# A change to a kernel

A Trainium2 kernel in raw Bass. Each change is traced through the code before it is run; then its result is given, and at the end why.

## The inputs

From the reference program:

~~~python
kernel_name = 'mk_prb_d1_jaxref_r8_fd708a'
_drawn_inputs = setup_inputs
def setup_inputs(seed: int=0):
    np.random.seed(seed)
    _w = jnp.asarray
    def _L0_attn_setup():
        import jax, jax.numpy as jnp
        import numpy as np
        N_HEADS = 16
        LOCAL_WINDOW = 64
        ROPE_BASE = 10000.0
        def _rotate_half(x):
            x1 = x[..., 0::2]
            x2 = x[..., 1::2]
            return jnp.stack((-x2, x1), axis=-1).reshape(x.shape)
        def _rope_cache(T, hd, dtype):
            half = hd // 2
            inv_freq = 1.0 / ROPE_BASE ** (jnp.arange(half, dtype=dtype) / half)
            t = jnp.arange(T, dtype=dtype)
            freqs = t[:, None] * inv_freq[None, :]
            cos = jnp.repeat(jnp.cos(freqs), 2, axis=-1)
            sin = jnp.repeat(jnp.sin(freqs), 2, axis=-1)
            return (cos, sin)
        key = jax.random.key(seed)
        k1, k2, k3, k4 = jax.random.split(key, 4)
        B, T, C = (2, 256, 128)
        x = jax.random.normal(k1, (B, T, C), dtype=jnp.float32)
        Wqkv = jax.random.normal(k2, (3 * C, C), dtype=jnp.float32) * 0.02
        Wproj = jax.random.normal(k3, (C, C), dtype=jnp.float32) * 0.02
        bproj = jax.random.normal(k4, (C,), dtype=jnp.float32) * 0.02
        return {'x': x, 'Wqkv': Wqkv, 'Wproj': Wproj, 'bproj': bproj}
    _L0_attn_in = _L0_attn_setup()
    def _L0_ffn_setup():
        import jax, jax.numpy as jnp
        import numpy as np
        NUM_EXPERTS = 8
        TOP_K = 2
        D = 128
        H = 4 * D
        B, S = (4, 256)
        key = jax.random.key(seed)
        ks = jax.random.split(key, 8)
        s = 0.02
        return {'x': jax.random.normal(ks[0], (B, S, D), dtype=jnp.float32), 'gate_w': jax.random.normal(ks[1], (NUM_EXPERTS, D), dtype=jnp.float32) * s, 'gate_b': jnp.zeros((NUM_EXPERTS,), dtype=jnp.float32), 'w1': jax.random.normal(ks[2], (NUM_EXPERTS, D, H), dtype=jnp.float32) * s, 'b1': jnp.zeros((NUM_EXPERTS, H), dtype=jnp.float32), 'w2': jax.random.normal(ks[3], (NUM_EXPERTS, H, D), dtype=jnp.float32) * s, 'b2': jnp.zeros((NUM_EXPERTS, D), dtype=jnp.float32)}
    _L0_ffn_in = _L0_ffn_setup()
    _d = {'L0_attn_x': _L0_attn_in['x'], 'L0_attn_Wqkv': _L0_attn_in['Wqkv'], 'L0_attn_Wproj': _L0_attn_in['Wproj'], 'L0_attn_bproj': _L0_attn_in['bproj'], 'L0_ffn_gate_w': _L0_ffn_in['gate_w'], 'L0_ffn_gate_b': _L0_ffn_in['gate_b'], 'L0_ffn_w1': _L0_ffn_in['w1'], 'L0_ffn_b1': _L0_ffn_in['b1'], 'L0_ffn_w2': _L0_ffn_in['w2'], 'L0_ffn_b2': _L0_ffn_in['b2']}
    _x0 = _d['L0_attn_x']
    _d['L0_attn_x'] = jax.random.normal(jax.random.fold_in(jax.random.key(seed), 1), (32, 256, 128), dtype=_x0.dtype)
    del _x0
    return _d
def setup_inputs(seed=0):
    import zlib
    import numpy as np
    out = dict(_drawn_inputs(seed))
    spreads = {'L0_ffn_gate_b': (0.0, 0.1), 'L0_ffn_b1': (0.0, 0.48), 'L0_ffn_b2': (0.0, 0.1)}
    factors = {'L0_attn_Wqkv': 6.39, 'L0_attn_Wproj': 6.27, 'L0_attn_bproj': 2.773}
    for name, (base, spread) in spreads.items():
        noise = np.random.default_rng([zlib.crc32(name.encode()), seed]).standard_normal(out[name].shape)
        drawn = base * np.exp(spread * noise) if base else spread * noise
        out[name] = jnp.asarray(drawn.astype(out[name].dtype))
    for name, factor in factors.items():
        out[name] = (out[name] * factor).astype(out[name].dtype)
    return out
~~~

## The kernel

This version passes the check below. Parts that the changes do not touch are left out, as marked.

~~~python
import concourse.bass as bass
from concourse import mybir
from contextlib import ExitStack
NT = 64
NP = 32
NU = 4 * NP
NE = 8
SL = 256
NS = 64 + 7
CUT = 26
NW = 4
NV = 2
NQ = 4
GR = (0,) + tuple(range(4, NT + 1, 6))
BT = (0, 2) + tuple(range(4, NT + 1, 3))
NG = len(GR) - 1
NR = (0, 1, 2, 3, 4, 6, 9, 10, 11)
NB = len(BT) - 1
W = 132
ROW0 = 2 + NS * SL
CAP = 64 * 128 + SL
NF = 16
def halves(i):
    return 1 if i % 10 == 9 else 2
WE = 512 + 512 + 4 + 128
AHEAD = 10
FIRST = -22
FREE = 28
SOON = 12
ROUTE = 18
SPREAD = (1.0, 1.7, 2.6, 2.1)
def schedule():
    order = [("warm", 16), ("clear",)]
# ... lines 34 to 37 left out
    first = ((), (), (), (("yT", -7),))
    middle = ((("add", 20), ("out", -4), ("mput", 4), ("residual", -8)), (("hi", 19),),
              (("norm_y", -6), ("rest", 18), ("mget", 2), ("expand", 2)), (("rope", 21), ("mid", 17)))
    late = ((("turn_qk", 20), ("lo", 16), ("write", 16)), (("turn_o", -5), ("msplit", 7), ("write", 15)),
            (("qk", 22), ("turn_y", -6)), (("lo", 17), ("vload", 5), ("load", 13), ("proj", -7), ("turn_m", 5)))
    def norm_first(q):
        i, k = divmod(q - FIRST, 4)
        for n, what in ((2 * i + 2, ("", "xt", "vput", "")[k]), (2 * i + 3, ("", "", "", "xt")[k]),
                        (2 * i + 1, ("vput", "", "", "")[k])):
            if what and 2 <= n < NB:
                order.append((what, n))
    def norm_middle(q):
        if q - ROUTE in (7, 8):
            order.append(("route", q - ROUTE - 1))
        if ROUTE + 12 <= q < ROUTE + 21:
            order.append(("table", q - ROUTE - 12))
    def norm_late(q):
        i, k = divmod(q - FIRST, 4)
        for n, what in ((2 * i + 2, ("turn", "vg", "vstore", "")[k]), (2 * i + 3, ("", "", "turn", "vg")[k]),
                        (2 * i + 1, ("vstore", "", "", "")[k])):
            if what and 2 <= n < NB:
                order.append((what, n))
        d = q - FIRST
        some = [(3, d)] if d < 3 else [divmod(n, 3) for n in (2 * d + 6, 2 * d + 7) if n < 27]
        some += [(g, 8 - FIRST - 4 * (g - 1) + q) for g in (9, 10) if 6 <= FIRST + 4 * (g - 1) - q <= 8]
        for g, p in some:
            order.append(("stats", g, p))
            if p == 2 and g + 1 in NR:
                order.append(("norm", NR.index(g + 1) - 1))
        for g in range(2, NG):
            d = FIRST + 4 * (g - 1) - q
            order.extend(("apply", g, j) for j, at in enumerate((4, 3, 2, 2, 1, 0) if g > 2 else (4, 1, 1, 2, 1, 0)) if d == at)
        if -9 <= q < -9 + 2 * NQ:
            order.append(("ones", q + 9))
        if q - FIRST in (4, 5, 6):
            order.append(("bias", q - FIRST - 4))
        if q >= 1 and q % 3 == 1 and q // 3 <= 2 * NE:
            order.append(("pack", q // 3 // 2, q // 3 % 2))
        if q - ROUTE in (0, 1, 3, 4, 5, 6, 8, 9):
            order.append(("route", {0: 0, 1: 1, 3: 2, 4: 3, 5: 4, 6: 5, 8: 8, 9: 9}[q - ROUTE]))
        if q == ROUTE + 6 or q == ROUTE + 7:
            order.append(("count", q - ROUTE - 6))
        if q == ROUTE + 9:
            order.append(("clear_ends",))
    def put(stages, q):
        for what, d in stages[q % 4]:
            if what in ("lo", "write") and (d == (17 if what == "lo" else 16)) != ((q + d) // 4 < SOON):
                continue
            if 0 <= (q + d) // 4 < (FREE if what in ("turn_m", "mput", "mget") else NP):
                order.append((what, (q + d) // 4))
    def maxima(q):
        for what, d in (("mput", 5), ("turn_m", 6), ("mget", 3)):
            if (q + d) % 4 == 0 and FREE <= (q + d) // 4 < NP:
                order.append((what, (q + d) // 4))
    def pieces(k):
        return [k] if 0 <= k < 6 else [n for n in (2 * k - 6, 2 * k - 5) if n < NP] if k >= 6 else []
    moved, due = 0, 0.0
    routed = ROUTE + 10
    for q in range(FIRST, NU + 12):
# ... lines 97 to 116 left out
        if q < -AHEAD and (q - FIRST) % 2:
# ... lines 118 to 120 left out
        put(late, q)
# ... lines 122 to 131 left out
        due += SPREAD[q % 4] if q >= routed else 0
        while moved < 2 * NT and moved < due:
            order.append(("scatter", moved // 2, moved % 2, q + AHEAD + 1))
            moved += 1
# ... lines 136 to 145 left out
def attention_moe_kernel(nc, x, wqkv, wproj, bproj, gate_w, gate_b, w1, b1, w2, b2, cf, cb, out):
# ... lines 147 to 149 left out
    ALU = mybir.AluOpType
    ACT = mybir.ActivationFunctionType
    AX = mybir.AxisListType
    P = 128
    F = 512
    NEG = -3.0e38
    EPS = 1e-5
    SCALE = 8.0 ** -0.5
    ORDER = schedule()
    SC0, ST0 = 4 * CUT + 1 + AHEAD, 4 * CUT + 1
    TWO = NU - AHEAD
    Dst = [nc.dram_tensor(f"stack_{i}", (2, 6, P, 256), bf16).ap() for i in range(3)]
    Vd = nc.dram_tensor("values", (NT * P, P), f32).ap()
    Md = nc.dram_tensor("maxima", (2, 3 * 32, P), bf16).ap()
    Xs = nc.dram_tensor("slots_x", (NE * CAP + (NS - 64) * SL, W), f32).ap()
    Wd = nc.dram_tensor("experts", (NE, P, WE), f32).ap()
    b2d = nc.dram_tensor("bias_2", (NE, P), f32).ap()
    Ys = nc.dram_tensor("chosen_y", (ROW0 + 2 * NT * 128, P), f32).ap()
    ctx = ExitStack()
    with ctx:
        def sb(name, shape, dt=f32):
            return ctx.enter_context(nc.sbuf_tensor(name, shape, dt))
        xr = sb("xr", [P, NT, P])
        xflat = sb("xn", [P, NT * W])
        xn = xflat[:].rearrange("p (t c) -> p t c", c=W)
# ... lines 175 to 186 left out
        first8 = cf_s[:, 1152:1160]
        number = cf_s[:, 1160:1160 + NS]
        first_row = cf_s[:, 1160 + NS:1160 + NS + NT]
# ... lines 190 to 195 left out
        upper = cb_s[:, 512:640]
        onesb = cb_s[:, 640:768]
# ... lines 198 to 207 left out
        QK = sb("QK", [P, NQ, 2, 8 * 256], bf16)
        V = sb("V", [P, NV, 3, 8, 48])
        Vt = sb("Vt", [P, 2, 3 * P])
# ... lines 211 to 214 left out
        PT = sb("PT", [P, 2, 1024])
# ... lines 216 to 219 left out
        yT = sb("yT", [P, 256])
# ... lines 221 to 229 left out
        G = sb("G", [P, NT * NE])
        zer = sb("zer", [P, 2 * W])
        t1 = hb[:, 0, 0:2, :].rearrange("p a b -> p (a b)")
        t2 = hb[:, 0, 2:4, :].rearrange("p a b -> p (a b)")
        inc_ = Vt[:].rearrange("p a c -> p (a c)")[:, 0:F + NE]
        inc3 = inc_.rearrange("p (t e) -> p t e", e=NE)
        zerb = zer[:].bitcast(bf16)
        oh1 = hb[:, 1, 0:2, :].rearrange("p a b -> p (a b)")
        oh2 = hb[:, 1, 2:4, :].rearrange("p a b -> p (a b)")
        wv_f = PT[:, 1, 512:640]
        cb_f = hb[:, 1, :, :].rearrange("p a b -> p (a b)")[:, 0:768]
        Mb = sb("Mb", [P, NT * NE], bf16)
        m1 = sb("m1", [P, NT])
        m2 = sb("m2", [P, NT])
        ix = sb("ix", [P, 2, NT])
        pe_ = sb("pe_", [P, NT])
        pw = sb("pw", [P, 2, NT])
        pof = sb("pof", [P, 2, NT])
        pos = sb("pos", [P, 2, NT], i32)
# ... lines 249 to 251 left out
        ones8 = sb("ones8", [P, NT])
# ... lines 253 to 256 left out
        ends = sb("ends", [P, NE], i32)
# ... lines 258 to 260 left out
        ps = ctx.enter_context(nc.psum_tensor("ps", [P, 8, 512], f32))
        def semaphore(name):
            return ctx.enter_context(nc.semaphore(name))
        d_i, d_q, d_c, d_cb, d_k, d_z = (semaphore(n) for n in ("d_i", "d_q", "d_c", "d_cb", "d_k", "d_z"))
        d_vs = [semaphore(f"d_vs{i}") for i in range(2)]
        d_vl = [semaphore(f"d_vl{i}") for i in range(NV)]
        d_b2 = semaphore("d_b2")
        d_b, d_bt, e_bt, a_bt, v_wv = (semaphore(n) for n in ("d_b", "d_bt", "e_bias", "a_bias", "v_wv"))
        d_x = [semaphore(f"d_x{g}") for g in range(NG)]
        d_sc = [semaphore(f"d_sc{i}") for i in range(2)]
        d_w = [semaphore(f"d_w{i}") for i in range(3)]
        d_r = [semaphore(f"d_r{i}") for i in range(NQ)]
        d_m = [semaphore(f"d_m{i}") for i in range(2)]
        d_v = [semaphore(f"d_v{i}") for i in range(2)]
        d_e = [semaphore(f"d_e{i}") for i in range(4)]
        d_ew = [semaphore(f"d_ew{i}") for i in range(NW)]
        d_ey = [semaphore(f"d_ey{i}") for i in range(4)]
        d_g = [semaphore(f"d_g{i}") for i in range(NF)]
        d_o, d_one = semaphore("d_o"), semaphore("d_one")
        e_xt, e_vg, e_rt, e_qk, e_qt, e_sc, e_mt, e_st = (semaphore("e_" + n) for n in (
            "xt", "values", "route", "qk", "qkT", "scores", "maxT", "scoresT"))
        e_pv, e_ot, e_yt, e_pr, e_xs, e_up, e_dn = (semaphore("e_" + n) for n in (
            "pv", "outT", "yT", "proj", "slotT", "up", "down"))
        v_init, v_bst, v_stat, v_nrm, v_xn, v_gate, v_rt, v_rs = (semaphore("v_" + n) for n in (
            "init", "bnstats", "stat", "norm", "xn", "gate", "route", "slots"))
        v_rb, v_rc, v_rr, v_mx, v_ms, v_rd, v_ys, v_att = (semaphore("v_" + n) for n in (
            "rope_b", "rope", "rest", "max", "msplit", "recip", "y", "attention"))
        v_xs, v_to, v_wt, v_y, v_cmb, v_end, v_pos, v_tb = (semaphore("v_" + n) for n in (
            "slotT", "slot_row", "slot_weight", "expert", "combine", "last_slot", "position", "table"))
        a_xn, a_xt, a_px, a_vp, a_ve, a_hi, a_mid, a_mt = (semaphore("a_" + n) for n in (
            "xn", "xnT", "gate_exp", "values", "spread", "hi", "mid", "maxT"))
        a_exp, a_os, a_yt, a_gel = (semaphore("a_" + n) for n in ("exp", "out", "yT", "gelu"))
        p_init, p_cb, p_nrm, p_xn, p_lo, p_b, p_cmb, p_rt, p_row = (semaphore("p_" + n) for n in (
            "init", "const", "norm", "xn", "lo", "bias", "combine", "route", "row"))
        block = ctx.enter_context(nc.Block())
        LOADS_Q = 4 * 16
        LOADS_C = 16
        LOADS_K = 3 * 16
        PACKED = 16 * (2 * NE + 2)
        TABLE = 33
        PNRM = 14
        ON_POOL, ON_ACT = (0, 3, 4), (1, 2, 5)
# ... lines 303 to 307 left out
        def xn_ready(u):
            if u < GR[2]:
                return v_xn, u + 1
            g, j = divmod(u - GR[2], 6)
            return (p_xn, 3 * g + ON_POOL.index(j) + 1) if j in ON_POOL else (a_xn, 3 * g + ON_ACT.index(j) + 1)
        def factors(g):
            return max(i for i in range(len(NR)) if NR[i] <= g) - 1
        def bank(n):
            return (7, 4)[n] if n < 2 else 6 - n % 2
        def stb(u):
            return 0 if u >= TWO and (u - TWO) % 2 else 2
        def vy(i):
            return sum(1 + halves(u) for u in range(i))
        def dey(i):
            return sum(16 * halves(u) for u in range(i % 4, i, 4))
        def batch(u):
            return u // 2 if u < 4 else (u - 4) // 3 + 2
        def v3(t):
            return t[:].rearrange("p (t e) -> p t e", e=NE)
        def b64(ap):
            return ap.unsqueeze(1).broadcast_to((P, NT, NE))
        def b8(ap):
            return ap.unsqueeze(2).broadcast_to((P, NT, NE))
        def qk_rows(i, g, n, s, hh, c0, w):
            return QK[64 * g:64 * g + n, s, i, hh * 256 + c0:hh * 256 + c0 + w]
        @block.sync
        def _(e):
            for g in range(NG):
                e.dma_start(xr[:, GR[g]:GR[g + 1], :], xv[:, GR[g]:GR[g + 1], :]).then_inc(d_x[g], 16)
            for what, *a in ORDER:
                if what == "vstore":
# ... lines 339 to 442 left out
        def _(e):
            b4, b5, b6, b7 = [], [], [], []
            for what, *a in ORDER:
# ... lines 446 to 449 left out
                elif what == "turn":
                    n = a[0]
                    B = bank(n)
# ... lines 453 to 460 left out
                elif what == "vg":
                    n = a[0]
                    B = bank(n)
# ... lines 464 to 479 left out
                elif what == "bias" and a[0] == 0:
                    e.wait_ge(d_i, 16)
                    e.wait_ge(d_b, 16)
                    for sem, v in b4:
                        e.wait_ge(sem, v)
                    for c in range(4):
                        k = e.transpose(ps[:, 4, c * NE:(c + 1) * NE], b1r[:, c * P:(c + 1) * P], identf[0:NE, 0:NE])
                    k.then_inc(e_bt, 1)
                    b4 = [(a_bt, 1)]
                elif what == "count":
                    e.wait_ge(p_cb, 1)
                    e.wait_ge(p_rt, 6)
                    for sem, v in b5:
                        e.wait_ge(sem, v)
                    e.matmul(ps[:, 5, :], upper if a[0] else onesb, Mb[:], start=True, stop=True,
                             skip_group_check=True).then_inc(e_rt, 1)
                    b5 = [(v_rt, 11 if a[0] else 10)]
                elif what == "qk":
                    b = a[0]
                    for sem, v in b5:
                        e.wait_ge(sem, v)
                    e.wait_ge(a_xt, batch(2 * b + 1) + 1)
                    e.wait_ge(d_q, LOADS_Q)
# ... lines 503 to 542 left out
                elif what == "turn_m":
                    b = a[0]
                    for sem, v in b5:
                        e.wait_ge(sem, v)
                    e.wait_ge(v_ms, 2 * b + 2)
                    e.transpose(ps[0:96, 5, 0:64].bitcast(bf16), ms[:, b % 2, :], identb).then_inc(e_mt, 1)
                    b5 = [(a_mt, b + 1)]
                elif what == "scoresT":
                    b, t, c = a[0] // 4, a[0] // 2 % 2, a[0] % 2
                    s = b % NQ
                    B = stb(a[0])
# ... lines 554 to 670 left out
        def _(e):
            nrm = 0
            e.memset(zer[:], 0.0).then_inc(v_init, 1)
            for what, *a in ORDER:
# ... lines 675 to 720 left out
                elif what == "vput":
# ... lines 722 to 724 left out
                    e.tensor_tensor(G[:, u0 * NE:u1 * NE].rearrange("p (t e) -> p t e", e=NE),
                                    ps[:, bank(n), 0:(u1 - u0) * 136].rearrange("p (t e c) -> p t e c", c=17, e=NE)[
                                        :, :, :, 16], gb_s[:].unsqueeze(1).broadcast_to((P, u1 - u0, NE)),
                                    ALU.add).then_inc(v_gate, 1)
                elif what == "route":
                    part = a[0]
                    if part == 0:
                        e.wait_ge(v_gate, NB)
                        e.reduce_max(m1[:], v3(G), AX.X).then_inc(v_rt, 1)
                        e.wait_ge(v_rt, 1)
                        e.tensor_tensor(v3(t1), v3(G), b8(m1[:]), ALU.is_equal).then_inc(v_rt, 1)
                    elif part == 1:
                        e.wait_ge(p_rt, 1)
                        e.reduce_max(ix[:, 0, :], v3(t1), AX.X).then_inc(v_rt, 1)
                        e.wait_ge(v_rt, 3)
                        e.tensor_tensor(v3(oh1), b64(first8), b8(ix[:, 0, :]), ALU.is_equal).then_inc(v_rt, 1)
                    elif part == 2:
                        e.wait_ge(p_rt, 3)
                        e.reduce_max(m2[:], v3(t2), AX.X).then_inc(v_rt, 1)
                        e.wait_ge(v_rt, 5)
                        e.tensor_tensor(v3(t1), v3(t2), b8(m2[:]), ALU.is_equal).then_inc(v_rt, 1)
                    elif part == 3:
                        e.wait_ge(p_rt, 4)
                        e.reduce_max(ix[:, 1, :], v3(t1), AX.X).then_inc(v_rt, 1)
                        e.wait_ge(v_rt, 7)
                        e.tensor_tensor(v3(oh2), b64(first8), b8(ix[:, 1, :]), ALU.is_equal).then_inc(v_rt, 1)
                    elif part == 5:
                        e.wait_ge(p_rt, 7)
                        e.reciprocal(pw[:, 0, :], m1[:]).then_inc(v_rt, 1)
                    elif part == 6:
                        for i in range(2):
                            e.wait_ge(d_vs[i], 16 * (NB // 2))
                        e.wait_ge(p_init, 3)
                        e.tensor_scalar(inc3[:, 0, :], first8, -float(CAP), 8.0 * CAP, ALU.mult, ALU.add).then_inc(v_rs, 1)
                        e.wait_ge(e_rt, 1)
                        for ex in range(NE):
                            k = e.tensor_tensor_scan(inc3[:, 1:, ex], ones8[:], v3(ps[:, 5, :])[:, :, ex],
                                                     float(ex * CAP), ALU.mult, ALU.add)
                        k.then_inc(v_rt, 1)
                    elif part == 7:
                        e.wait_ge(e_rt, 2)
                        e.wait_ge(v_rs, 1)
                        e.wait_ge(v_rt, 10)
                        e.tensor_tensor(t1[:], ps[:, 5, :], inc_[:, 0:F], ALU.add).then_inc(v_rt, 1)
                    elif part == 8:
                        e.tensor_copy(ends[:], inc3[:, NT, :]).then_inc(v_end, 1)
                    elif part == 9:
                        for n, u in enumerate((t2, t1)):
                            e.wait_ge(p_rt, 9 + n)
                            e.reduce_sum(pof[:, n, :], v3(u), AX.X).then_inc(v_rs, 1)
                        e.wait_ge(v_rs, 3)
                        e.tensor_copy(pos[:], pof[:]).then_inc(v_pos, 1)
                elif what == "table":
                    part = a[0]
                    tt = hb[:, 0, :, :].rearrange("p a b -> p (a b)")[:, 0:NS * NE].rearrange("p (t e) -> p t e", e=NE)
                    def by_unit(ap):
                        return ap.unsqueeze(2).broadcast_to((P, NS, NE))
                    def by_expert(ap):
                        return ap.unsqueeze(1).broadcast_to((P, NS, NE))
                    if part == 0:
# ... lines 785 to 797 left out
                    elif part == 1:
# ... lines 799 to 814 left out
                        e.scalar_tensor_tensor(out=c8[:, 9, :], in0=pg[:, 1:], scalar=1024.0, in1=pg[:, 0:NE], op0=ALU.add,
                                               op1=ALU.subtract).then_inc(v_tb, 1)
                        e.tensor_scalar(over[:, 1:2], over[:, 0:1], 2.0, 0.0, ALU.mult, ALU.add).then_inc(v_tb, 1)
                        e.wait_ge(v_tb, 16)
                        e.tensor_scalar(acc[:, 2, :], odd, over[:, 1:2], None, ALU.subtract).then_inc(v_tb, 1)
                    elif part == 2:
                        e.wait_ge(v_tb, 17)
                        e.wait_ge(v_rs, 3)
# ... lines 823 to 826 left out
                    elif part == 4:
                        e.wait_ge(v_tb, 19)
                        e.reduce_sum(acc[:, 0, :], tt, AX.X).then_inc(v_tb, 1)
                    elif part == 5:
                        e.wait_ge(v_tb, 20)
# ... lines 832 to 963 left out
        def _(e):
# ... lines 965 to 976 left out
            for what, *a in ORDER:
# ... lines 978 to 1000 left out
                elif what == "expand":
# ... lines 1002 to 1005 left out
                    else:
                        e.wait_ge(p_init, 2)
                    e.activation(V[:, b % NV, :, :, :].rearrange("p w n (a s) -> p (w n) a s", s=16)[:, :, 0:3:2, 0:8],
                                 Vc[:, b % NV, :, :].rearrange("p w (n a s) -> p (w n) a s", a=2, s=8),
# ... lines 1010 to 1014 left out
                elif what == "route" and a[0] == 4:
                    e.wait_ge(p_rt, 5)
                    e.activation(pe_[:], pe_[:], ACT.Exp).then_inc(a_px, 1)
# ... lines 1018 to 1085 left out
        def _(e):
# ... lines 1087 to 1093 left out
            for what, *a in ORDER:
# ... lines 1095 to 1119 left out
                elif what == "lo":
# ... lines 1121 to 1123 left out
                    e.tensor_tensor(sp[:, b % 2, :, 2, :], rr[:, b % 2, :].rearrange("p (a t) -> p a t", a=2),
                                    sp[:, b % 2, :, 1, :], ALU.subtract).then_inc(p_lo, 1)
                elif what == "route":
                    part = a[0]
                    if part == 0:
                        e.wait_ge(v_rt, 2)
                        e.tensor_tensor(v3(t1), v3(t1), b64(first8), ALU.mult).then_inc(p_rt, 1)
                        e.tensor_copy(xn[:, :, P], first_row).then_inc(p_row, 1)
                    elif part == 1:
                        e.wait_ge(v_rt, 4)
                        e.tensor_scalar(t2[:], oh1[:], NEG, 0.0, ALU.mult, ALU.add).then_inc(p_rt, 1)
                        e.wait_ge(p_rt, 2)
                        e.tensor_tensor(t2[:], t2[:], G[:], ALU.add).then_inc(p_rt, 1)
                        e.tensor_scalar(xn[:, :, P + 1], ix[:, 0, :], -1.0, 8.0, ALU.mult, ALU.add).then_inc(p_row, 1)
                    elif part == 2:
                        e.wait_ge(v_rt, 6)
                        e.tensor_tensor(v3(t1), v3(t1), b64(first8), ALU.mult).then_inc(p_rt, 1)
                        e.tensor_tensor(pe_[:], m2[:], m1[:], ALU.subtract).then_inc(p_rt, 1)
                    elif part == 3:
                        e.wait_ge(v_rt, 8)
                        e.tensor_tensor(Mb[:], oh1[:], oh2[:], ALU.add).then_inc(p_rt, 1)
                    elif part == 4:
                        e.wait_ge(a_px, 1)
                        e.tensor_scalar(m1[:], pe_[:], 1.0, 0.0, ALU.add, ALU.add).then_inc(p_rt, 1)
                    elif part == 6:
                        e.wait_ge(v_rt, 9)
                        e.tensor_tensor(pw[:, 1, :], pe_[:], pw[:, 0, :], ALU.mult).then_inc(p_rt, 1)
                        e.wait_ge(p_rt, 8)
                        e.tensor_copy(xn[:, :, P + 3], pw[:, 1, :]).then_inc(p_row, 1)
                        e.tensor_tensor(xn[:, :, P + 2], pw[:, 0, :], pw[:, 1, :], ALU.subtract).then_inc(p_row, 1)
                    elif part == 7:
                        e.wait_ge(v_rt, 11)
                        e.tensor_tensor(t2[:], t1[:], oh1[:], ALU.mult).then_inc(p_rt, 1)
                        e.wait_ge(p_rt, 9)
                        e.tensor_tensor(t1[:], t1[:], oh2[:], ALU.mult).then_inc(p_rt, 1)
                elif what == "scatter":
                    u, n, unit_ = a
                    if u == 0:
                        e.wait_ge(v_pos, 1)
                        e.wait_ge(p_row, 4)
                        e.wait_ge(v_xn, GR[2])
                        e.wait_ge(a_xn, (NT - GR[2]) // 2)
                        e.wait_ge(p_xn, (NT - GR[2]) // 2)
                    e.wait_ge(e_sc, min(unit_, NU))
                    e.indirect_dma_start(out=Xs, out_offset=bass.IndirectOffsetOnAxis(ap=pos[:, n, u:u + 1], axis=0),
                                         in_=xn[:, u, :], in_offset=None).then_inc(d_sc[n], 16)
                elif what == "down":
                    i = a[0]
# ... lines 1172 to 1182 left out
def _constants():
# ... lines 1184 to 1190 left out
    C = np.repeat(cos[:, d // 2], 16, axis=1)
    S = np.repeat(sin[:, d // 2] * sign, 16, axis=1)
    C = np.concatenate([C, C], 1).reshape(2, 128, 256).transpose(1, 0, 2).reshape(128, 512)
    S = np.concatenate([S, S], 1).reshape(2, 128, 256).transpose(1, 0, 2).reshape(128, 512)
# ... lines 1195 to 1214 left out
    own = r[None, :] < 64
# ... lines 1216 to 1220 left out
def kernel(**inputs):
# ... lines 1222 to 1236 left out
    args = [nc.dram_tensor(k, a.shape, _mybir.dt.from_np(a.dtype), kind="ExternalInput").ap()
            for k, a in arrays.items()]
    o = nc.dram_tensor("out_0", (8192, 128), _mybir.dt.float32, kind="ExternalOutput").ap()
# ... lines 1240 to 1243 left out
~~~

## The check

Each version is built for the chip and then run in the instruction-level simulator with its race detector on. The run must end, and the outputs must be finite and agree with the reference within bounds. A version can fail by a data race, a semaphore race, a deadlock, NaN or inf, wrong values, a read of memory that it has not written, or a refusal by the build. The simulator fills memory that was never written with NaN and refuses most reads of bytes that still belong to an earlier tile. The race detector takes semaphore waits and drains, with what follows from them, as order. Queue order serves between TensorE's matmuls and transposes, except in the row-tile case below; on another engine it does not order a compute instruction's write after an earlier compute instruction's read, whatever the distance. It also counts as data races, when nothing orders them, two engines on one PSUM bank and 32-partition quadrant, reads included; two matmuls from different row tiles of one tiling mode into one bank and quadrant; and two Pool instructions in which different Q7 cores both read or both write the same 16 partitions, the cores being counted from each operand's start partition. A wait on an engine's compute instruction covers its earlier compute instructions. Most reads of SBUF or PSUM bytes last written under another tensor's name are refused, padding included.

## Change 1, to the kernel above

~~~diff
--- before.py
+++ after.py
@@ -27,18 +27,22 @@
 FIRST = -22
 FREE = 28
 SOON = 12
-ROUTE = 18
-SPREAD = (1.0, 1.7, 2.6, 2.1)
+RT = (0, 22, 40, NT)
+NRT = len(RT) - 1
+def routed(k):
+    return FIRST + 4 * ((BT.index(RT[k + 1]) - 2) // 2)
+ROUTE = routed(NRT - 1)
+SPREAD = (1.05, 1.05, 2.0, 1.05)
 def schedule():
     order = [("warm", 16), ("clear",)]
     order += [("stats", 0, p) for p in range(2)] + [("norm", 0), ("turn", 0), ("xt", 0), ("turn", 1), ("xt", 1)]
     order += [("stats", 1, p) for p in range(3)] + [("norm", 1), ("vg", 0), ("vput", 0), ("vstore", 0), ("vg", 1),
                                                     ("vput", 1), ("vstore", 1)]
     order += [("stats", 2, p) for p in range(3)] + [("norm", 2)]
-    first = ((), (), (), (("yT", -7),))
+    first = ((("lo", 16),), (), (), (("yT", -7),))
     middle = ((("add", 20), ("out", -4), ("mput", 4), ("residual", -8)), (("hi", 19),),
               (("norm_y", -6), ("rest", 18), ("mget", 2), ("expand", 2)), (("rope", 21), ("mid", 17)))
-    late = ((("turn_qk", 20), ("lo", 16), ("write", 16)), (("turn_o", -5), ("msplit", 7), ("write", 15)),
+    late = ((("turn_qk", 20), ("write", 16)), (("turn_o", -5), ("msplit", 7), ("write", 15)),
             (("qk", 22), ("turn_y", -6)), (("lo", 17), ("vload", 5), ("load", 13), ("proj", -7), ("turn_m", 5)))
     def norm_first(q):
         i, k = divmod(q - FIRST, 4)
@@ -47,8 +51,9 @@
             if what and 2 <= n < NB:
                 order.append((what, n))
     def norm_middle(q):
-        if q - ROUTE in (7, 8):
-            order.append(("route", q - ROUTE - 1))
+        for k in range(NRT):
+            if q - routed(k) == 6:
+                order.extend([("route", k, 6), ("route", k, 7)])
         if ROUTE + 12 <= q < ROUTE + 21:
             order.append(("table", q - ROUTE - 12))
     def norm_late(q):
@@ -73,10 +78,9 @@
             order.append(("bias", q - FIRST - 4))
         if q >= 1 and q % 3 == 1 and q // 3 <= 2 * NE:
             order.append(("pack", q // 3 // 2, q // 3 % 2))
-        if q - ROUTE in (0, 1, 3, 4, 5, 6, 8, 9):
-            order.append(("route", {0: 0, 1: 1, 3: 2, 4: 3, 5: 4, 6: 5, 8: 8, 9: 9}[q - ROUTE]))
-        if q == ROUTE + 6 or q == ROUTE + 7:
-            order.append(("count", q - ROUTE - 6))
+        for k in range(NRT):
+            for part in {0: (0,), 1: (1,), 3: (2,), 4: (3, 4), 5: (5,), 7: (9,)}.get(q - routed(k), ()):
+                order.append(("route", k, part))
         if q == ROUTE + 9:
             order.append(("clear_ends",))
     def put(stages, q):
@@ -91,8 +95,13 @@
                 order.append((what, (q + d) // 4))
     def pieces(k):
         return [k] if 0 <= k < 6 else [n for n in (2 * k - 6, 2 * k - 5) if n < NP] if k >= 6 else []
+    def scatters(q):
+        nonlocal moved, due
+        due += SPREAD[q % 4] if q >= routed(0) + 8 else 0
+        while moved < 2 * NT and moved < due:
+            order.append(("scatter", moved // 2, moved % 2, q + AHEAD + 1))
+            moved += 1
     moved, due = 0, 0.0
-    routed = ROUTE + 10
     for q in range(FIRST, NU + 12):
         if q == 4 * CUT + 1:
             order.append(("up", 0))
@@ -118,6 +127,11 @@
             order.append(("warm", 3))
         if 0 <= q + AHEAD < NU:
             order.append(("scores", q + AHEAD))
+        if q >= ROUTE + 2:
+            scatters(q)
+        for k in range(NRT):
+            if q - routed(k) == 5:
+                order.append(("count", k))
         put(late, q)
         maxima(q)
         if q == 4 * CUT - 1:
@@ -129,10 +143,8 @@
                 order.extend([("eload", i), ("wload", i)])
         if q == 4 * CUT:
             order.extend([("etr", 0), ("etr", 1)])
-        due += SPREAD[q % 4] if q >= routed else 0
-        while moved < 2 * NT and moved < due:
-            order.append(("scatter", moved // 2, moved % 2, q + AHEAD + 1))
-            moved += 1
+        if q < ROUTE + 2:
+            scatters(q)
         k = q - (4 * CUT + 2)
         for n in pieces(k):
             order.append(("fetch", n))
@@ -231,8 +243,8 @@
         zer = sb("zer", [P, 2 * W])
         t1 = hb[:, 0, 0:2, :].rearrange("p a b -> p (a b)")
         t2 = hb[:, 0, 2:4, :].rearrange("p a b -> p (a b)")
-        inc_ = Vt[:].rearrange("p a c -> p (a c)")[:, 0:F + NE]
-        inc3 = inc_.rearrange("p (t e) -> p t e", e=NE)
+        inc_ = sb("inc", [P, F + NE])
+        inc3 = inc_[:].rearrange("p (t e) -> p t e", e=NE)
         zerb = zer[:].bitcast(bf16)
         oh1 = hb[:, 1, 0:2, :].rearrange("p a b -> p (a b)")
         oh2 = hb[:, 1, 2:4, :].rearrange("p a b -> p (a b)")
@@ -322,12 +334,15 @@
             return sum(16 * halves(u) for u in range(i % 4, i, 4))
         def batch(u):
             return u // 2 if u < 4 else (u - 4) // 3 + 2
-        def v3(t):
-            return t[:].rearrange("p (t e) -> p t e", e=NE)
-        def b64(ap):
-            return ap.unsqueeze(1).broadcast_to((P, NT, NE))
-        def b8(ap):
-            return ap.unsqueeze(2).broadcast_to((P, NT, NE))
+        def v3(ap):
+            return ap.rearrange("p (t e) -> p t e", e=NE)
+        def by_tile(ap, m):
+            return ap.unsqueeze(1).broadcast_to((P, m, NE))
+        def by_gate(ap, m):
+            return ap.unsqueeze(2).broadcast_to((P, m, NE))
+        def counts(k, i):
+            m = (RT[k + 1] - RT[k]) * NE
+            return ps[:, 5, 64 + 224 * i:64 + 224 * i + m]
         def qk_rows(i, g, n, s, hh, c0, w):
             return QK[64 * g:64 * g + n, s, i, hh * 256 + c0:hh * 256 + c0 + w]
         @block.sync
@@ -441,7 +456,7 @@
             e.wait_ge(d_o, 16 * NP)
         @block.tensor
         def _(e):
-            b4, b5, b6, b7 = [], [], [], []
+            b4, b5, b6, b7, counted = [], [], [], [], []
             for what, *a in ORDER:
                 if what == "warm":
                     e.wait_ge(v_init, 1)
@@ -487,13 +502,16 @@
                     k.then_inc(e_bt, 1)
                     b4 = [(a_bt, 1)]
                 elif what == "count":
+                    k_ = a[0]
                     e.wait_ge(p_cb, 1)
-                    e.wait_ge(p_rt, 6)
+                    e.wait_ge(p_rt, 10 * k_ + 6)
                     for sem, v in b5:
                         e.wait_ge(sem, v)
-                    e.matmul(ps[:, 5, :], upper if a[0] else onesb, Mb[:], start=True, stop=True,
-                             skip_group_check=True).then_inc(e_rt, 1)
-                    b5 = [(v_rt, 11 if a[0] else 10)]
+                    for i, mat in enumerate((onesb, upper)):
+                        k = e.matmul(counts(k_, i), mat, Mb[:, RT[k_] * NE:RT[k_ + 1] * NE], start=True, stop=True,
+                                     skip_group_check=True)
+                    k.then_inc(e_rt, 1)
+                    counted = [(v_rt, 11 * k_ + 11)]
                 elif what == "qk":
                     b = a[0]
                     for sem, v in b5:
@@ -546,7 +564,7 @@
                         e.wait_ge(sem, v)
                     e.wait_ge(v_ms, 2 * b + 2)
                     e.transpose(ps[0:96, 5, 0:64].bitcast(bf16), ms[:, b % 2, :], identb).then_inc(e_mt, 1)
-                    b5 = [(a_mt, b + 1)]
+                    b5, counted = [(a_mt, b + 1)] + counted, []
                 elif what == "scoresT":
                     b, t, c = a[0] // 4, a[0] // 2 % 2, a[0] % 2
                     s = b % NQ
@@ -727,53 +745,61 @@
                                         :, :, :, 16], gb_s[:].unsqueeze(1).broadcast_to((P, u1 - u0, NE)),
                                     ALU.add).then_inc(v_gate, 1)
                 elif what == "route":
-                    part = a[0]
+                    k, part = a
+                    u0, u1 = RT[k], RT[k + 1]
+                    m, own = u1 - u0, slice(u0, u1)
+                    g, w = slice(u0 * NE, u1 * NE), slice(0, (u1 - u0) * NE)
+                    rt, rs_ = 11 * k, 1 + 2 * k
                     if part == 0:
-                        e.wait_ge(v_gate, NB)
-                        e.reduce_max(m1[:], v3(G), AX.X).then_inc(v_rt, 1)
-                        e.wait_ge(v_rt, 1)
-                        e.tensor_tensor(v3(t1), v3(G), b8(m1[:]), ALU.is_equal).then_inc(v_rt, 1)
+                        e.wait_ge(v_gate, BT.index(u1))
+                        if k:
+                            e.wait_ge(v_rs, rs_)
+                        e.reduce_max(m1[:, own], v3(G[:, g]), AX.X).then_inc(v_rt, 1)
+                        e.wait_ge(v_rt, rt + 1)
+                        e.tensor_tensor(v3(t1[:, w]), v3(G[:, g]), by_gate(m1[:, own], m), ALU.is_equal).then_inc(v_rt, 1)
                     elif part == 1:
-                        e.wait_ge(p_rt, 1)
-                        e.reduce_max(ix[:, 0, :], v3(t1), AX.X).then_inc(v_rt, 1)
-                        e.wait_ge(v_rt, 3)
-                        e.tensor_tensor(v3(oh1), b64(first8), b8(ix[:, 0, :]), ALU.is_equal).then_inc(v_rt, 1)
+                        e.wait_ge(p_rt, 10 * k + 1)
+                        e.reduce_max(ix[:, 0, own], v3(t1[:, w]), AX.X).then_inc(v_rt, 1)
+                        e.wait_ge(v_rt, rt + 3)
+                        e.tensor_tensor(v3(oh1[:, w]), by_tile(first8, m), by_gate(ix[:, 0, own], m),
+                                        ALU.is_equal).then_inc(v_rt, 1)
                     elif part == 2:
-                        e.wait_ge(p_rt, 3)
-                        e.reduce_max(m2[:], v3(t2), AX.X).then_inc(v_rt, 1)
-                        e.wait_ge(v_rt, 5)
-                        e.tensor_tensor(v3(t1), v3(t2), b8(m2[:]), ALU.is_equal).then_inc(v_rt, 1)
+                        e.wait_ge(p_rt, 10 * k + 3)
+                        e.reduce_max(m2[:, own], v3(t2[:, w]), AX.X).then_inc(v_rt, 1)
+                        e.wait_ge(v_rt, rt + 5)
+                        e.tensor_tensor(v3(t1[:, w]), v3(t2[:, w]), by_gate(m2[:, own], m), ALU.is_equal).then_inc(v_rt, 1)
                     elif part == 3:
-                        e.wait_ge(p_rt, 4)
-                        e.reduce_max(ix[:, 1, :], v3(t1), AX.X).then_inc(v_rt, 1)
-                        e.wait_ge(v_rt, 7)
-                        e.tensor_tensor(v3(oh2), b64(first8), b8(ix[:, 1, :]), ALU.is_equal).then_inc(v_rt, 1)
+                        e.wait_ge(p_rt, 10 * k + 4)
+                        e.reduce_max(ix[:, 1, own], v3(t1[:, w]), AX.X).then_inc(v_rt, 1)
+                        e.wait_ge(v_rt, rt + 7)
+                        e.tensor_tensor(v3(oh2[:, w]), by_tile(first8, m), by_gate(ix[:, 1, own], m),
+                                        ALU.is_equal).then_inc(v_rt, 1)
                     elif part == 5:
-                        e.wait_ge(p_rt, 7)
-                        e.reciprocal(pw[:, 0, :], m1[:]).then_inc(v_rt, 1)
+                        e.wait_ge(p_rt, 10 * k + 7)
+                        e.reciprocal(pw[:, 0, own], m1[:, own]).then_inc(v_rt, 1)
                     elif part == 6:
-                        for i in range(2):
-                            e.wait_ge(d_vs[i], 16 * (NB // 2))
-                        e.wait_ge(p_init, 3)
-                        e.tensor_scalar(inc3[:, 0, :], first8, -float(CAP), 8.0 * CAP, ALU.mult, ALU.add).then_inc(v_rs, 1)
-                        e.wait_ge(e_rt, 1)
+                        if k == 0:
+                            e.wait_ge(p_init, 3)
+                            e.tensor_scalar(inc3[:, 0, :], first8, -float(CAP), 8.0 * CAP, ALU.mult,
+                                            ALU.add).then_inc(v_rs, 1)
+                        e.wait_ge(v_rs, rs_)
+                        e.wait_ge(e_rt, k + 1)
                         for ex in range(NE):
-                            k = e.tensor_tensor_scan(inc3[:, 1:, ex], ones8[:], v3(ps[:, 5, :])[:, :, ex],
-                                                     float(ex * CAP), ALU.mult, ALU.add)
-                        k.then_inc(v_rt, 1)
+                            j = e.tensor_tensor_scan(inc3[:, u0 + 1:u1 + 1, ex], ones8[:, 0:m], v3(counts(k, 0))[:, :, ex],
+                                                     float(ex * CAP) if k == 0 else inc3[:, u0, ex:ex + 1],
+                                                     ALU.mult, ALU.add)
+                        j.then_inc(v_rt, 1)
                     elif part == 7:
-                        e.wait_ge(e_rt, 2)
-                        e.wait_ge(v_rs, 1)
-                        e.wait_ge(v_rt, 10)
-                        e.tensor_tensor(t1[:], ps[:, 5, :], inc_[:, 0:F], ALU.add).then_inc(v_rt, 1)
-                    elif part == 8:
-                        e.tensor_copy(ends[:], inc3[:, NT, :]).then_inc(v_end, 1)
+                        e.wait_ge(v_rt, rt + 10)
+                        e.tensor_tensor(t1[:, w], counts(k, 1), inc_[:, g], ALU.add).then_inc(v_rt, 1)
                     elif part == 9:
+                        if k == NRT - 1:
+                            e.tensor_copy(ends[:], inc3[:, NT, :]).then_inc(v_end, 1)
                         for n, u in enumerate((t2, t1)):
-                            e.wait_ge(p_rt, 9 + n)
-                            e.reduce_sum(pof[:, n, :], v3(u), AX.X).then_inc(v_rs, 1)
-                        e.wait_ge(v_rs, 3)
-                        e.tensor_copy(pos[:], pof[:]).then_inc(v_pos, 1)
+                            e.wait_ge(p_rt, 10 * k + 9 + n)
+                            e.reduce_sum(pof[:, n, own], v3(u[:, w]), AX.X).then_inc(v_rs, 1)
+                        e.wait_ge(v_rs, rs_ + 2)
+                        e.tensor_copy(pos[:, :, own], pof[:, :, own]).then_inc(v_pos, 1)
                 elif what == "table":
                     part = a[0]
                     tt = hb[:, 0, :, :].rearrange("p a b -> p (a b)")[:, 0:NS * NE].rearrange("p (t e) -> p t e", e=NE)
@@ -819,7 +845,7 @@
                         e.tensor_scalar(acc[:, 2, :], odd, over[:, 1:2], None, ALU.subtract).then_inc(v_tb, 1)
                     elif part == 2:
                         e.wait_ge(v_tb, 17)
-                        e.wait_ge(v_rs, 3)
+                        e.wait_ge(v_rs, 1 + 2 * NRT)
                         e.tensor_tensor(tt, by_unit(number), by_expert(c8[:, 6, :]), ALU.is_ge).then_inc(v_tb, 1)
                     elif part == 3:
                         e.wait_ge(v_tb, 18)
@@ -1012,9 +1038,10 @@
                     e.wait_ge(e_bt, 1)
                     e.activation(b1s[:].rearrange("p e c -> p c e"), ps[:, 4, 0:32].rearrange("p (c e) -> p c e", e=NE),
                                  ACT.Copy).then_inc(a_bt, 1)
-                elif what == "route" and a[0] == 4:
-                    e.wait_ge(p_rt, 5)
-                    e.activation(pe_[:], pe_[:], ACT.Exp).then_inc(a_px, 1)
+                elif what == "route" and a[1] == 4:
+                    e.wait_ge(p_rt, 10 * a[0] + 5)
+                    own = slice(RT[a[0]], RT[a[0] + 1])
+                    e.activation(pe_[:, own], pe_[:, own], ACT.Exp).then_inc(a_px, 1)
                 elif what == "hi":
                     b = a[0]
                     e.wait_ge(e_qt, b + 1)
@@ -1124,46 +1151,52 @@
                     e.tensor_tensor(sp[:, b % 2, :, 2, :], rr[:, b % 2, :].rearrange("p (a t) -> p a t", a=2),
                                     sp[:, b % 2, :, 1, :], ALU.subtract).then_inc(p_lo, 1)
                 elif what == "route":
-                    part = a[0]
+                    k, part = a
+                    own = slice(RT[k], RT[k + 1])
+                    m = RT[k + 1] - RT[k]
+                    g, w = slice(RT[k] * NE, RT[k + 1] * NE), slice(0, m * NE)
+                    rt, pr = 11 * k, 10 * k
                     if part == 0:
-                        e.wait_ge(v_rt, 2)
-                        e.tensor_tensor(v3(t1), v3(t1), b64(first8), ALU.mult).then_inc(p_rt, 1)
-                        e.tensor_copy(xn[:, :, P], first_row).then_inc(p_row, 1)
+                        e.wait_ge(v_rt, rt + 2)
+                        e.tensor_tensor(v3(t1[:, w]), v3(t1[:, w]), by_tile(first8, m), ALU.mult).then_inc(p_rt, 1)
+                        e.tensor_copy(xn[:, own, P], first_row[:, own]).then_inc(p_row, 1)
                     elif part == 1:
-                        e.wait_ge(v_rt, 4)
-                        e.tensor_scalar(t2[:], oh1[:], NEG, 0.0, ALU.mult, ALU.add).then_inc(p_rt, 1)
-                        e.wait_ge(p_rt, 2)
-                        e.tensor_tensor(t2[:], t2[:], G[:], ALU.add).then_inc(p_rt, 1)
-                        e.tensor_scalar(xn[:, :, P + 1], ix[:, 0, :], -1.0, 8.0, ALU.mult, ALU.add).then_inc(p_row, 1)
+                        e.wait_ge(v_rt, rt + 4)
+                        e.tensor_scalar(t2[:, w], oh1[:, w], NEG, 0.0, ALU.mult, ALU.add).then_inc(p_rt, 1)
+                        e.wait_ge(p_rt, pr + 2)
+                        e.tensor_tensor(t2[:, w], t2[:, w], G[:, g], ALU.add).then_inc(p_rt, 1)
+                        e.tensor_scalar(xn[:, own, P + 1], ix[:, 0, own], -1.0, 8.0, ALU.mult, ALU.add).then_inc(p_row, 1)
                     elif part == 2:
-                        e.wait_ge(v_rt, 6)
-                        e.tensor_tensor(v3(t1), v3(t1), b64(first8), ALU.mult).then_inc(p_rt, 1)
-                        e.tensor_tensor(pe_[:], m2[:], m1[:], ALU.subtract).then_inc(p_rt, 1)
+                        e.wait_ge(v_rt, rt + 6)
+                        e.tensor_tensor(v3(t1[:, w]), v3(t1[:, w]), by_tile(first8, m), ALU.mult).then_inc(p_rt, 1)
+                        e.tensor_tensor(pe_[:, own], m2[:, own], m1[:, own], ALU.subtract).then_inc(p_rt, 1)
                     elif part == 3:
-                        e.wait_ge(v_rt, 8)
-                        e.tensor_tensor(Mb[:], oh1[:], oh2[:], ALU.add).then_inc(p_rt, 1)
+                        e.wait_ge(v_rt, rt + 8)
+                        e.tensor_tensor(Mb[:, g], oh1[:, w], oh2[:, w], ALU.add).then_inc(p_rt, 1)
                     elif part == 4:
-                        e.wait_ge(a_px, 1)
-                        e.tensor_scalar(m1[:], pe_[:], 1.0, 0.0, ALU.add, ALU.add).then_inc(p_rt, 1)
+                        e.wait_ge(a_px, k + 1)
+                        e.tensor_scalar(m1[:, own], pe_[:, own], 1.0, 0.0, ALU.add, ALU.add).then_inc(p_rt, 1)
                     elif part == 6:
-                        e.wait_ge(v_rt, 9)
-                        e.tensor_tensor(pw[:, 1, :], pe_[:], pw[:, 0, :], ALU.mult).then_inc(p_rt, 1)
-                        e.wait_ge(p_rt, 8)
-                        e.tensor_copy(xn[:, :, P + 3], pw[:, 1, :]).then_inc(p_row, 1)
-                        e.tensor_tensor(xn[:, :, P + 2], pw[:, 0, :], pw[:, 1, :], ALU.subtract).then_inc(p_row, 1)
+                        e.wait_ge(v_rt, rt + 9)
+                        e.tensor_tensor(pw[:, 1, own], pe_[:, own], pw[:, 0, own], ALU.mult).then_inc(p_rt, 1)
+                        e.wait_ge(p_rt, pr + 8)
+                        e.tensor_copy(xn[:, own, P + 3], pw[:, 1, own]).then_inc(p_row, 1)
+                        e.tensor_tensor(xn[:, own, P + 2], pw[:, 0, own], pw[:, 1, own], ALU.subtract).then_inc(p_row, 1)
                     elif part == 7:
-                        e.wait_ge(v_rt, 11)
-                        e.tensor_tensor(t2[:], t1[:], oh1[:], ALU.mult).then_inc(p_rt, 1)
-                        e.wait_ge(p_rt, 9)
-                        e.tensor_tensor(t1[:], t1[:], oh2[:], ALU.mult).then_inc(p_rt, 1)
+                        e.wait_ge(v_rt, rt + 11)
+                        e.tensor_tensor(t2[:, w], t1[:, w], oh1[:, w], ALU.mult).then_inc(p_rt, 1)
+                        e.wait_ge(p_rt, pr + 9)
+                        e.tensor_tensor(t1[:, w], t1[:, w], oh2[:, w], ALU.mult).then_inc(p_rt, 1)
                 elif what == "scatter":
                     u, n, unit_ = a
-                    if u == 0:
-                        e.wait_ge(v_pos, 1)
-                        e.wait_ge(p_row, 4)
-                        e.wait_ge(v_xn, GR[2])
-                        e.wait_ge(a_xn, (NT - GR[2]) // 2)
-                        e.wait_ge(p_xn, (NT - GR[2]) // 2)
+                    if u in RT and n == 0:
+                        k = RT.index(u)
+                        e.wait_ge(v_pos, k + 1)
+                        e.wait_ge(p_row, 4 * k + 4)
+                        for sem in (v_xn, a_xn, p_xn):
+                            v = [xn_ready(t)[1] for t in range(u, RT[k + 1]) if xn_ready(t)[0] is sem]
+                            if v:
+                                e.wait_ge(sem, max(v))
                     e.wait_ge(e_sc, min(unit_, NU))
                     e.indirect_dma_start(out=Xs, out_offset=bass.IndirectOffsetOnAxis(ap=pos[:, n, u:u + 1], axis=0),
                                          in_=xn[:, u, :], in_offset=None).then_inc(d_sc[n], 16)
~~~

### Trace

1. Hunks in order.
 - Constants: `RT = (0, 22, 40, NT)`, `routed(k)`, a new `ROUTE`, a new `SPREAD`; `("lo", 16)` moves from late to first.
 - Schedule: `("route", k, part)` is issued per chunk, `("count", k)` goes before `put(late, q)`, and scatters start at `routed(0) + 8`, placed by `scatters`.
 - Buffers: `inc_` becomes its own SBUF tensor, no longer an alias of `Vt`.
 - Helpers: `by_tile`, `by_gate`, `counts` (slices of PSUM bank 5).
 - TensorE: two matmuls per count into bank 5, and a `counted` list handed to `turn_m`.
 - VectorE, ScalarE, Pool: the route parts work on chunk slices, with `v_rt` +11, `p_rt` +10, `v_rs` +2, `p_row` +4, and `a_px`, `e_rt`, `v_pos` +1 per chunk.
 - Scatter: waits at u = 0, 22, 40.

2. Chunk positions. `BT` is 0, 2, 4, 7, ..., 64, so `BT.index(22)` = 8, `BT.index(40)` = 14 and `BT.index(64)` = 22. `routed` gives -10, 2, 18, and `ROUTE` stays 18. Part 0 waits `v_gate` 8, 14, 22. Batch 7 is put where 2i+1 = 7 and k = 0, that is q = -10; batch 13 at q = 2; batch 21 at q = 18. The gate batches are issued in the same q as the route, in `norm_first`. The order of the calls in a q is left out (schedule); the original used the same relation at q = 18, so the last chunk keeps it and the others repeat it.

3. Semaphore counts. VectorE: part 0 gives 2, part 1 gives 4, part 2 gives 6, part 3 gives 8, part 5 gives 9, part 6 gives 10, part 7 gives 11. Pool: 1, 3, 5, 6, 7, 8, 10. The bases `11 * k` and `10 * k` match. For k = 1, `v_rt` waits run from 12 to 21 and `p_rt` waits from 11 to 20. `v_rs` is 1 from the row-0 write plus 2 per chunk: 3, 5, 7. Part 9 waits `rs_ + 2` = 3, 5, 7, and table part 2 waits 7. Chunks occupy q = -10..-3, 2..9 and 18..25, so none overlap.

4. Can the chunk order deadlock? Parts 3 and 4 are at +4, `count` and part 5 at +5, parts 6 and 7 at +6, part 9 at +7. `count` needs `p_rt` 10k+6, from Pool part 3 at +4. VectorE part 6 needs `e_rt` k+1, from +5. Pool part 7 needs `v_rt` rt+11 from VectorE part 7, and part 9 needs `p_rt` up to 10k+10. None of these waits points to a later entry.

5. Reuse of `t1`, `t2`, `oh1`, `oh2`. For k ≥ 1, part 0 first waits `v_rs` 1+2k, so the earlier reduces of `t2` and `t1` are done. Those reduces had waited for Pool's products, which read `oh1`, `oh2` and `t1`. `cb_f` shares bytes with `oh1`: part 1, now at q = -9, waits `p_rt` 1, and a wait on a Pool compute instruction covers earlier Pool compute work. Whether the constant conversion stands before the Pool loop is left out.

6. `inc_`. Row 0 is written under `if k == 0`, then `v_rs` 1 is waited. Chunk 0 writes rows 1..22, chunk 1 rows 23..40, chunk 2 rows 41..64. The [P, 1] initial value `inc3[:, u0, ex:ex + 1]` is row 22 or 40, written by the previous scan, whose `v_rt` was waited in part 7. Part 7 reads rows u0..u1-1, all written. The scan takes one PSUM tensor and one SBUF tensor, and the `t1` add does too, so the PSUM page's limit of one PSUM tensor input holds. Growth is 2080 bytes per partition; the total cannot be formed.

7. `counts`. Widths are 176, 144, 192. The ones part spans columns 64..255 at most, the upper part 288..479, inside the 512 of bank 5. `turn_m` writes `ps[0:96, 5, 0:64]`, disjoint columns. Both count matmuls use `start=True`; the second clears written bits over the bank, but nothing accumulates afterwards.

8. Does the next bank-5 writer wait for the count reads? `count` no longer sets `b5`; `turn_m` does, by `[(a_mt, b + 1)] + counted`. Counts are at q = -5, 7, 23, each 3 modulo 4, and late[3] ends with `("turn_m", 5)`, giving b = 0, 3, 7. `count` is appended just before `put(late, q)`. No other late[3] entry is known to use bank 5 (`proj` is partly left out). The following `turn` or `qk` therefore waits `v_rt` 11k+11.

9. The same bank raises another question: `turn_m` waits only the old `b5` and `v_ms`, so do its write and the copy counted by `a_mt` collide with the scans? The PSUM page says any two engines on one bank and quadrant collide, reads included, so disjoint columns do not help. VectorE part 6 itself waits `v_rs` and `e_rt`, neither covering `turn_m`. Order must come from an earlier VectorE wait.

10. For k = 0, part 6 is at q = -4, where q - FIRST = 18, i = 4, k = 2: `vput` 10 is issued there in `norm_first`. For k = 1, q = 8 gives `vput` 16. Both VectorE and ScalarE appear to take `vput` (`v_gate`, `a_vp`) from one bank, so one must wait for the other. If VectorE waits `a_vp`, that covers the `a_mt` copy of the previous q and closes the question. The wait lines are left out. For k = 2, q = 24 has no `vput` (n = 24 ≥ 22). There `("out", -4)` for b = 5 and `("residual", -8)` for b = 4 come in middle[0]; their waits, and the position of exp and pv, are left out. `proj` 4 precedes `turn_m`, so an `e_pr` wait alone would not cover it. This place is neither closed nor shown broken.

11. Scatter. The first is at q = -2 with `unit_` = 9; scores up to 8 have been issued, so `e_sc` 9 is reachable, and scatters follow the scores of their q. The rate is 5.15 per four q, so scatter 44 (u = 22) comes near q = 32, after chunk 1's `pos` at q = 9, and u = 40 later still, after q = 25. All 128 are out near q = 97, before `etr` at 104. The `xn_ready` maxima per semaphore cover the tiles of the chunk, and `p_row` 4k+4 covers the four row columns.

12. `pos[:, :, own]` for chunk k+1 is written while scatters read other columns, so those bytes are disjoint. `clear_ends` now follows some scatters; the destination rows lie past each expert's end, and its waits are left out. `lo` with 16 in first[0] keeps the `SOON` filter; it only moves earlier within its q.

13. Weighing: counts, slices, order and reuse agree everywhere printed. The riskiest access is the VectorE scan of `counts(k_, 0)` beside the `turn_m` transpose and its copy in bank 5. The line `b5, counted = [(a_mt, b + 1)] + counted, []` protects the next writer; the order against `turn_m` itself rests on waits issued just before part 6. A bank conflict there is the main way to fail. The forecast is a narrow pass.

Verdict before the run: it passes the check (chance of passing: 57 in 100).

### Result

The version failed with a data race.

~~~text
PsumBankConflict: PSUM bank conflict (core 0): DVE READ(ps) and the earlier Activation READ(ps) both use PSUM bank 5, partitions 0-31, and nothing orders them: the earlier instruction is Activation instruction #65 and engine DVE is only synchronized with Activation instructions through #60.
Prior Instruction I-15943 : ACT Activation wait:S[e_maxT]>=1 out=[dt.bfloat16@mT_set:[[256, 96], [1, 128]]] in=[dt.bfloat16@ps_set+5120:[[8192, 96], [1, 128]], 0, 1, 0] func=ActivationFunctionType.Copy  update:S[a_maxT]++1
Current Instruction I-13171 : DVE TensorScalarPtr wait:S[e_route]>=1 out=[dt.float32@inc_set+8:[[520, 128], [8, 22]]] in=[dt.float32@ones8_set:[[64, 128], [1, 22]], 0, dt.float32@ps_set+2624:[[4096, 128], [8, 22]]] op0=AluOpType.mult reverse0=False op1=AluOpType.add reverse1=False apply_transpose=False is_tensor_scalar_addr=False is_scalar_tensor_tensor=True is_tensor_tensor_scan=True negate_second_output=False 
~~~

## Trying a fix

Step 9 found this bank-5 fault: Activation #65 (`e_maxT` >= 1, the first `turn_m` copy) against chunk 0's scan; VectorE is synchronized only through #60. All three scans need `turn_m` b = 0, 3, 7 finished: `a_mt` 1, 4, 8. Waiting on VectorE avoids holding TensorE.

~~~diff
--- before.py
+++ after.py
@@ -785,4 +785,5 @@
                         e.wait_ge(v_rs, rs_)
                         e.wait_ge(e_rt, k + 1)
+                        e.wait_ge(a_mt, (routed(k) + 10) // 4 + 1)
                         for ex in range(NE):
                             j = e.tensor_tensor_scan(inc3[:, u0 + 1:u1 + 1, ex], ones8[:, 0:m], v3(counts(k, 0))[:, :, ex],
~~~

`a_mt` counts the copy, which itself waits for the transpose, so both accesses precede the scans and part 7. The next bank-5 writer already waits for `v_rt` through `counted`. The new wait could deadlock only if ScalarE, before that copy, needed later VectorE work; the printed order makes this unlikely. The larger risk is a second race hidden by the first, in left-out uses of `hb` or around `clear_ends`. Chance of passing: 77 in 100.

The patched version passed the check.

The run confirms that the added wait removes the reported race and deadlocks nothing; the patched version was not run on a chip. It cures the fault, keeps the whole change, and holds VectorE until ScalarE's copy is done. The forecast's "the printed order makes this unlikely" was a guess: ScalarE's place for that copy is left out. The try also named only ScalarE as a way to deadlock; TensorE's queue up to that transpose could have needed later VectorE work as well.

## Why change 1 failed

The check and the Trainium skill's PSUM page decide by bank × quadrant, reads included, so disjoint columns do not help. Before the change, `count` waited `b5`; by the printed lines that carried the preceding `turn_m`'s `a_mt` order through `e_rt` to VectorE. After it, `count` still waits `b5`, but it stands ahead of the `turn_m` of its own q, so `e_rt` says nothing of that `turn_m` or its copy, and that `turn_m` does not wait for the scans. On a chip, overlapping ScalarE and VectorE reads were measured as `PSUM_COLLISION`, with wrong data.

The trace in hindsight. Step 9 asked the right question; step 10 left it open, hoping that a `vput` wait "covers the `a_mt` copy of the previous q". Of ScalarE's own compute work, a wait on `a_vp` covers only what comes up to the instruction that raises it, and the place of the copy in ScalarE's order is not printed. If `("mput", 4)` in `middle[0]` is the copy, it stands at q = -4, 8 and 24, the same q as part 6; which of the two is issued first is left out. With the place open, step 13 still forecast a pass.

Step 8 asked about the next bank-5 writer but answered for the one after `turn_m`. The writer that follows the count is `turn_m` itself, which does not wait `counted`. Before the change, the count set `b5`, which held the next bank-5 writer until the reads were done. In the patched version the scans come after that `turn_m` and its copy instead.

Step 3 also miscounts, without harm: for k = 1 the `v_rt` waits run to 22, not 21, because Pool part 7 waits `rt + 11`.

To carry over. When a PSUM producer is moved ahead of another writer of the same bank and quadrant, check that every reader of the first result is ordered against the second writer and that writer's readers on other engines, even at disjoint columns.
